# Expert-output gather folded into the residual by accumulating indirect DMAs, with per-group completion semaphores and grouped output stores

A Trainium2 kernel in raw Bass, reviewed for correctness before it was run.

## The reference

~~~python
import numpy as np
import jax
import jax.numpy as jnp
def _softmax(x, axis=-1):
    return jax.nn.softmax(x, axis=axis)
def _gelu(x):
    return jax.nn.gelu(x, approximate=True)
def _silu(x):
    return jax.nn.silu(x)
def _sigmoid(x):
    return jax.nn.sigmoid(x)
def _layernorm(x, axis=-1, eps=1e-05):
    m = jnp.mean(x, axis=axis, keepdims=True)
    v = jnp.var(x, axis=axis, keepdims=True)
    return (x - m) / jnp.sqrt(v + eps)
def _scatter_add(tgt, idx, src, axis=0):
    return tgt.at[idx].add(src)
def _segment_sum(src, seg, n):
    return jax.ops.segment_sum(src, seg, n)
kernel_name = 'mk_macaron_d1_jaxref_r4_98a085'
def setup_inputs(seed: int=0):
    np.random.seed(seed)
    _w = jnp.asarray
    def _L0_attn_setup():
        import jax, jax.numpy as jnp
        import numpy as np
        B, T = (4, 512)
        D_MODEL = 256
        N_HEADS = 8
        HEAD_DIM = 64
        KV_LRANK = 64
        def _orthogonalize_per_head(w):
            chunks = w.reshape(N_HEADS, HEAD_DIM, D_MODEL)
            def ns(m):
                A = m @ m.T
                Bm = 1.5 * jnp.eye(HEAD_DIM, dtype=m.dtype) - 0.5 * A
                return Bm @ m
            return jax.vmap(ns)(chunks).reshape(w.shape)
        key = jax.random.key(seed)
        ks = jax.random.split(key, 6)
        def lin(k, out_dim, in_dim):
            bound = 1.0 / np.sqrt(in_dim)
            return jax.random.uniform(k, (out_dim, in_dim), jnp.float32, -bound, bound)
        Wq = _orthogonalize_per_head(lin(ks[0], N_HEADS * HEAD_DIM, D_MODEL))
        return {'x': jax.random.normal(ks[1], (B, T, D_MODEL), jnp.float32), 'Wq': Wq, 'Wkv_down': lin(ks[2], KV_LRANK, D_MODEL), 'Wk_up': lin(ks[3], N_HEADS * HEAD_DIM, KV_LRANK), 'Wv_up': lin(ks[4], N_HEADS * HEAD_DIM, KV_LRANK), 'Wo': lin(ks[5], D_MODEL, N_HEADS * HEAD_DIM)}
    _L0_attn_in = _L0_attn_setup()
    def _L0_ffn_setup():
        import jax, jax.numpy as jnp
        import numpy as np
        B, S, H, I, E = (2, 1024, 256, 128, 8)
        key = jax.random.key(seed)
        ks = jax.random.split(key, 5)
        scale_h = 1.0 / np.sqrt(H)
        scale_i = 1.0 / np.sqrt(I)
        return {'hidden_states': jax.random.normal(ks[0], (B, S, H), dtype=jnp.float32), 'gate_w': jax.random.normal(ks[1], (E, H), dtype=jnp.float32) * scale_h, 'w_gate': jax.random.normal(ks[2], (E, I, H), dtype=jnp.float32) * scale_h, 'w_up': jax.random.normal(ks[3], (E, I, H), dtype=jnp.float32) * scale_h, 'w_down': jax.random.normal(ks[4], (E, H, I), dtype=jnp.float32) * scale_i}
    _L0_ffn_in = _L0_ffn_setup()
    _d = {'L0_attn_x': _L0_attn_in['x'], 'L0_attn_Wq': _L0_attn_in['Wq'], 'L0_attn_Wkv_down': _L0_attn_in['Wkv_down'], 'L0_attn_Wk_up': _L0_attn_in['Wk_up'], 'L0_attn_Wv_up': _L0_attn_in['Wv_up'], 'L0_attn_Wo': _L0_attn_in['Wo'], 'L0_ffn_gate_w': _L0_ffn_in['gate_w'], 'L0_ffn_w_gate': _L0_ffn_in['w_gate'], 'L0_ffn_w_up': _L0_ffn_in['w_up'], 'L0_ffn_w_down': _L0_ffn_in['w_down']}
    _x0 = _d['L0_attn_x']
    _d['L0_attn_x'] = jax.random.normal(jax.random.fold_in(jax.random.key(seed), 1), (4, 1024, 256), dtype=_x0.dtype)
    del _x0
    return _d
def reference(L0_attn_x, L0_attn_Wq, L0_attn_Wkv_down, L0_attn_Wk_up, L0_attn_Wv_up, L0_attn_Wo, L0_ffn_gate_w, L0_ffn_w_gate, L0_ffn_w_up, L0_ffn_w_down):
    def _L0_attn_ref(x, Wq, Wkv_down, Wk_up, Wv_up, Wo):
        import jax, jax.numpy as jnp
        import numpy as np
        B, T = (4, 512)
        D_MODEL = 256
        N_HEADS = 8
        HEAD_DIM = 64
        KV_LRANK = 64
        def _orthogonalize_per_head(w):
            chunks = w.reshape(N_HEADS, HEAD_DIM, D_MODEL)
            def ns(m):
                A = m @ m.T
                Bm = 1.5 * jnp.eye(HEAD_DIM, dtype=m.dtype) - 0.5 * A
                return Bm @ m
            return jax.vmap(ns)(chunks).reshape(w.shape)
        b, t, _ = x.shape
        q = (x @ Wq.T).reshape(b, t, N_HEADS, HEAD_DIM)
        kv_latent = x @ Wkv_down.T
        k = (kv_latent @ Wk_up.T).reshape(b, t, N_HEADS, HEAD_DIM)
        v = (kv_latent @ Wv_up.T).reshape(b, t, N_HEADS, HEAD_DIM)
        scale = HEAD_DIM ** (-0.5)
        scores = jnp.einsum('bqhd,bkhd->bhqk', q, k) * scale
        attn = jax.nn.softmax(scores, axis=-1)
        out = jnp.einsum('bhqk,bkhd->bqhd', attn, v)
        out = out.reshape(b, t, N_HEADS * HEAD_DIM)
        return out @ Wo.T
    def _L0_ffn_ref(hidden_states, gate_w, w_gate, w_up, w_down):
        import jax, jax.numpy as jnp
        import numpy as np
        B, S, H, I, E = (2, 1024, 256, 128, 8)
        b, s, h = hidden_states.shape
        x = hidden_states.reshape(-1, h)
        logits = x @ gate_w.T
        top_v = jnp.max(logits, axis=-1)
        sel = jnp.argmax(logits, axis=-1)
        rw = jax.nn.sigmoid(top_v)
        out = jnp.zeros_like(x)
        n_exp = gate_w.shape[0]
        for e in range(n_exp):
            mask = (sel == e).astype(x.dtype)
            xs = x * (rw * mask)[:, None]
            g = xs @ w_gate[e].T
            u = xs @ w_up[e].T
            out = out + u * jax.nn.silu(g) @ w_down[e].T
        return out.reshape(b, s, h)
    x = L0_attn_x
    x = x + 0.5 * _L0_ffn_ref(_layernorm(x, axis=-1), L0_ffn_gate_w, L0_ffn_w_gate, L0_ffn_w_up, L0_ffn_w_down)
    x = x + _L0_attn_ref(_layernorm(x, axis=-1), L0_attn_Wq, L0_attn_Wkv_down, L0_attn_Wk_up, L0_attn_Wv_up, L0_attn_Wo)
    x = x + 0.5 * _L0_ffn_ref(_layernorm(x, axis=-1), L0_ffn_gate_w, L0_ffn_w_gate, L0_ffn_w_up, L0_ffn_w_down)
    return x
_drawn_inputs = setup_inputs
def setup_inputs(seed=0):
    import zlib
    import numpy as np
    out = dict(_drawn_inputs(seed))
    spreads = {}
    factors = {'L0_attn_Wq': 3.989,
     'L0_attn_Wkv_down': 4.05,
     'L0_attn_Wk_up': 3.821,
     'L0_attn_Wv_up': 3.5,
     'L0_attn_Wo': 3.448}
    for name, (base, spread) in spreads.items():
        noise = np.random.default_rng([zlib.crc32(name.encode()), seed]).standard_normal(out[name].shape)
        drawn = base * np.exp(spread * noise) if base else spread * noise
        out[name] = jnp.asarray(drawn.astype(out[name].dtype))
    for name, factor in factors.items():
        out[name] = (out[name] * factor).astype(out[name].dtype)
    return out
~~~

## The kernel before

This version passed the check below.

Parts that the change does not touch are left out, as marked.

~~~python
from contextlib import ExitStack
import concourse.bass as bass
from concourse import mybir
from concourse.alu_op_type import AluOpType as ALU
ACT = mybir.ActivationFunctionType
F32 = mybir.dt.float32
BF16 = mybir.dt.bfloat16
F32R = mybir.dt.float32r
I32 = mybir.dt.int32
AX_X = mybir.AxisListType.X
ds = bass.ds
P = 128
D = 256
DC = D // P
BATCH = 4
SEQ = 1024
TOK = BATCH * SEQ
NT = TOK // P
HEADS = 8
HD = 64
PAIRS = HEADS // 2
EXPERTS = 8
INNER = 128
SLOT_TILES = NT + EXPERTS
SLOTS = SLOT_TILES * P
EPS = 1e-5
SCALE = HD ** -0.5
HALF = 512
QT = SEQ // P
KT = SEQ // P
STEPS = 2 * KT
BLOCKS = STEPS // 2
MAXES = QT * 2
LOADS = 4
LAG = 3
RING = 4
ROW_PAIRS = QT // 2
QUERY_BLOCKS = (3, 4)
ROUTER_BLOCKS = ((0, 7), (1, 0), (1, 7), (2, 0), (2, 3), (2, 4), (2, 7), (3, 0), (3, 3), (3, 4), (3, 6), (3, 7))
EARLY = len(ROUTER_BLOCKS)
MAX_PIECES = MAXES // BLOCKS
BACK = QT + ROW_PAIRS + 2
FOLD_O = (7, 4)
QUARTERS = HALF // P
PROBS = 2
def build(nc, x_in, gate_t, w_gu, w_dn, w_q, w_k, w_v, w_o_t, w_kvd, out):
    with ExitStack() as ctx:
        def sb(name, shape, dt=F32):
            return ctx.enter_context(nc.sbuf_tensor(name, shape, dt))
        sems = {}
        def sem(name):
            if name not in sems:
                sems[name] = ctx.enter_context(nc.semaphore(name))
            return sems[name]
        scaled_x = nc.dram_tensor("scaled_x", [TOK, D], F32, kind="Internal").ap()
        sorted_y = nc.dram_tensor("sorted_y", [SLOTS, D], F32, kind="Internal").ap()
# ... lines 57 to 122 left out
        ps = [ctx.enter_context(nc.psum_tensor(f"ps{i}", [P, 2, HALF], F32)) for i in range(3)]
        ps_o = ctx.enter_context(nc.psum_tensor("ps_o", [P, HALF], F32))
        ps_x = ctx.enter_context(nc.psum_tensor("ps_x", [P, HALF], F32))
# ... lines 126 to 130 left out
        out_tiles = out.rearrange("b (t p) d -> p (b t) d", p=P)
        def x_tile(t):
            return x_res[:, ds(t * D, D)] if not isinstance(t, int) else x_res[:, t * D:(t + 1) * D]
        def each(eng, n, body):
# ... lines 135 to 170 left out
        def act_transposed(act, tag):
            def body(i, first, between=None):
                for k in range(2):
                    n = 2 * i + k
# ... lines 175 to 177 left out
                    if not first:
                        act.wait_ge(sem(f"logit_{tag}"), n - 1)
                    nc.scalar.activation(x_col[:, k, :], banks[k], ACT.Copy).then_inc(sem(f"col_ready_{tag}"), 1)
            if tag == "f1":
                n = NT // LOADS // 4
# ... lines 183 to 218 left out
        def link(ins):
            link_count[0] += 1
            ins.then_inc(sem("dve_link"), 1)
            nc.vector.wait_ge(sem("dve_link"), link_count[0])
        def tile_stats(t, tag):
            nc.vector.bn_stats(stats[:, ds(t, 1), :], x_tile(t)).then_inc(sem(f"stats_{tag}"), 1)
        def dve_stats(dve, tag, t0, t1, part=0):
            dve_variance(dve, tag, t0, t1)
# ... lines 227 to 252 left out
        def dve_route(dve, tag):
# ... lines 254 to 272 left out
            nc.vector.tensor_tensor(st[:, 4, :], st[:, 4, :], st[:, 3, :], ALU.mult)
            nc.vector.tensor_tensor(st[:, 5, :], st[:, 5, :], st[:, 3, :], ALU.mult).then_inc(sem(f"scale_{tag}"), 1)
            dve.wait_ge(sem(f"ranks_{tag}"), 2)
            a, b = route_tmp(0), route_tmp(3)
# ... lines 277 to 333 left out
        def dve_tile_experts(dve, tag, ends):
# ... lines 335 to 348 left out
            for j in range(RING + LAG - 2, -1, -1):
                link(nc.vector.scalar_tensor_tensor(code, code, float(EXPERTS), digit(j), ALU.mult, ALU.add))
            nc.vector.tensor_copy(tile_experts[:, :], code).then_inc(sem(f"tile_expert_{tag}"), 1)
        def pe_tokens(pe, tag):
# ... lines 353 to 360 left out
        def act_hot_id(act, tag):
            act.wait_ge(sem(f"hot_hi_{tag}"), 1)
            nc.scalar.activation(hot_id[:, :, 1, :], hot_hi[:, :, :], ACT.Copy, scale=my_p[:, 0:1]) \
                .then_inc(sem(f"hot_id_{tag}"), 1)
        def pe_ranks(pe, tag):
# ... lines 366 to 371 left out
        def act_exp_top(act, tag):
            act.wait_ge(sem(f"top_{tag}"), 1)
            nc.scalar.activation(st[:, 3, :], st[:, 7, :], ACT.Exp, scale=-1.0).then_inc(sem(f"exp_top_{tag}"), 1)
        def act_scaled_rows(act, tag):
            act.wait_ge(sem(f"scale_{tag}"), 1)
            def body(i, first):
                for k in range(RING):
                    if not first:
                        act.wait_ge(sem(f"stored{k}_{tag}"), 16 * i)
                    for j in range(2):
                        t = 2 * (RING * i + k) + j
                        nc.scalar.activation(rows_store[:, k, j * D:(j + 1) * D], x_tile(t), ACT.Identity,
                                             bias=st[:, 5, ds(t, 1)], scale=st[:, 4, ds(t, 1)]) \
                            .then_inc(sem(f"scaled_{tag}"), 1)
            last = NT // (2 * RING) - 1
            body(0, True)
            with act.Fori(1, last) as i:
                body(i, False)
            act_hot_id(act, tag)
            body(last, False)
        def sp_scaled_rows(sp, tag):
            def body(i, first):
                for k in range(RING):
                    n = RING * i + k
                    row = n * 2 * P if first else sp.snap(n * 2 * P)
                    sp.wait_ge(sem(f"scaled_{tag}"), 2 * n + 2)
                    sp.dma_start(scaled_x[ds(row, 2 * P), :].rearrange("(j p) d -> p j d", j=2),
                                 rows_store[:, k, :].rearrange("p (j d) -> p j d", j=2)) \
                        .then_inc(sem(f"stored{k}_{tag}"), 16)
            body(0, True)
            with sp.Fori(1, NT // (2 * RING)) as i:
                body(i, False)
        def pool_sorted_rows(pool, tag):
# ... lines 405 to 407 left out
            for t in range(SLOT_TILES):
                k = t % RING
                if t >= RING:
                    pool.wait_ge(sem(f"in_turned_{tag}"), t - RING + 1)
                pool.indirect_dma_start(rows_in[:, k, :], None, scaled_x[:, :],
                                        bass.IndirectOffsetOnAxis(ap=token_of[:, t:t + 1], axis=0)) \
                    .then_inc(sem(f"in{k}_{tag}"), 16)
        def old(t, n):
# ... lines 416 to 418 left out
        def expert_tiles(eng, tile):
            for t in range(RING):
                tile(t, t % RING, False)
            with eng.Fori(0, (SLOT_TILES // RING - 2) // 2) as i:
                for h in range(2):
                    for k in range(RING):
# ... lines 425 to 427 left out
        def pe_experts(pe, tag):
            def turn(t, k):
                pe.wait_ge(sem(f"in{k}_{tag}"), 16 * (t // RING + 1) if isinstance(t, int) else (t - k) * 4 + 16)
                if old(t, 2):
                    pe.wait_ge(sem(f"rows_{tag}"), t - 1)
# ... lines 433 to 437 left out
            def load_experts(group):
                code = pe.value_load(tile_experts[0:1, ds(group, 1)], min_val=0, max_val=EXPERTS ** (RING + LAG) - 1)
                ready.append([code // EXPERTS ** j % EXPERTS for j in range(RING + LAG)])
            def gate_up(t, k, e):
# ... lines 442 to 444 left out
                for c in range(DC):
                    last = nc.tensor.matmul(banks[2 + k % 2][:, 0:2 * INNER], rows_t[:, k % 2, c * P:(c + 1) * P],
                                            gu_rows[:, ds(e * (DC * 2 * INNER) + c * 2 * INNER, 2 * INNER)],
                                            start=(c == 0), stop=(c == DC - 1))
                last.then_inc(sem(f"gate_up_{tag}"), 1)
            def turn_hidden(t, k):
                pe.wait_ge(sem(f"hid_{tag}"), t + 1)
                if old(t, 2):
                    pe.wait_ge(sem(f"hid_t_{tag}"), t - 1)
                nc.tensor.transpose(banks[4 + k % 2][:, 0:P], hid[:, k % 2, :], ident[:, :]) \
                    .then_inc(sem(f"hid_turned_{tag}"), 1)
            def down(t, k, e):
                pe.wait_ge(sem(f"hid_t_{tag}"), t + 1)
                if old(t, 2):
                    pe.wait_ge(sem(f"y_ready_{tag}"), t - 1)
                nc.tensor.matmul(banks[6 + k % 2][:, 0:D], hid_t[:, k % 2, :], dn_rows[:, ds(e * D, D)],
                                 start=True, stop=True).then_inc(sem(f"down_{tag}"), 1)
            def tile(t, k, ahead):
                if k == 0 and not ready:
                    load_experts(t // RING)
                if k == 0:
                    digits[:] = ready.pop()
                if in_range(t):
                    gate_up(t, k, digits[k + LAG])
                if in_range(t - LAG):
                    down(t - LAG, (k - LAG) % RING, digits[k])
                if k == 2 and ahead:
                    load_experts(t // RING + 1)
                if in_range(t + 2):
                    turn(t + 2, (k + 2) % RING)
                if in_range(t - 1):
                    turn_hidden(t - 1, (k - 1) % RING)
            pe.wait_ge(sem(f"experts_loaded_{tag}"), 32)
            pe.wait_ge(sem(f"tile_expert_{tag}"), 1)
            turn(0, 0)
            turn(1, 1)
            expert_tiles(pe, tile)
        def act_experts(act, tag):
            def y_out(t, k):
                act.wait_ge(sem(f"down_{tag}"), t + 1)
                if old(t, RING):
                    act.wait_ge(sem(f"y_stored{k}_{tag}"), 16 * (t // RING) if isinstance(t, int) else (t - k) * 4)
                nc.scalar.activation(y_rows[:, k, :], banks[6 + k % 2][:, 0:D], ACT.Copy) \
                    .then_inc(sem(f"y_ready_{tag}"), 1)
            def silu(t, k):
                act.wait_ge(sem(f"gate_up_{tag}"), t + 1)
                if old(t, 2):
                    act.wait_ge(sem(f"hid_{tag}"), t - 1)
                nc.scalar.activation(silu_g[:, k % 2, :], banks[2 + k % 2][:, 0:INNER], ACT.Silu) \
                    .then_inc(sem(f"silu_{tag}"), 1)
            def store(t, k):
                row = t * P if isinstance(t, int) else act.snap(t * P)
                act.wait_ge(sem(f"y_ready_{tag}"), t + 1)
                act.dma_start(sorted_y[ds(row, P), :], y_rows[:, k, :]).then_inc(sem(f"y_stored{k}_{tag}"), 16)
            def tile(t, k, ahead):
                if in_range(t):
                    silu(t, k)
                if in_range(t - LAG):
                    y_out(t - LAG, (k - LAG) % RING)
                if in_range(t - LAG - 1):
                    store(t - LAG - 1, (k - LAG - 1) % RING)
            expert_tiles(act, tile)
        def dve_experts(dve, tag):
            def copy_in(t, k):
                dve.wait_ge(sem(f"in_turned_{tag}"), t + 1)
                if old(t, 2):
                    dve.wait_ge(sem(f"gate_up_{tag}"), t - 1)
                nc.vector.tensor_copy(rows_t[:, k % 2, :], banks[k % 2][:, 0:D]).then_inc(sem(f"rows_{tag}"), 1)
            def copy_hidden(t, k):
                dve.wait_ge(sem(f"hid_turned_{tag}"), t + 1)
                if old(t, 2):
                    dve.wait_ge(sem(f"down_{tag}"), t - 1)
                nc.vector.tensor_copy(hid_t[:, k % 2, :], banks[4 + k % 2][:, 0:P]).then_inc(sem(f"hid_t_{tag}"), 1)
            def gated(t, k):
                dve.wait_ge(sem(f"silu_{tag}"), t + 1)
                if old(t, 2):
                    dve.wait_ge(sem(f"hid_turned_{tag}"), t - 1)
                nc.vector.tensor_tensor(hid[:, k % 2, :], silu_g[:, k % 2, :], banks[2 + k % 2][:, INNER:2 * INNER],
                                        ALU.mult).then_inc(sem(f"hid_{tag}"), 1)
            def tile(t, k, ahead):
                if in_range(t):
                    gated(t, k)
                if in_range(t + 2):
                    copy_in(t + 2, (k + 2) % RING)
                if in_range(t - 1):
                    copy_hidden(t - 1, (k - 1) % RING)
            copy_in(0, 0)
            copy_in(1, 1)
            expert_tiles(dve, tile)
        def pool_gather(pool, tag):
            for k in range(RING):
                pool.wait_ge(sem(f"y_stored{k}_{tag}"), 16 * (SLOT_TILES // RING))
            for t in range(NT):
                k = t % RING
                if t >= RING:
                    pool.wait_ge(sem(f"ffn_added_{tag}"), t - RING + 1)
                if tag == "f1" and t == NT // 2:
                    pool.memset(shift_row.bitcast(F32), 0.0).then_inc(sem("q_fill"), 1)
                    pool.memset(shift_ones.bitcast(F32), 0.0).then_inc(sem("q_fill"), 1)
                    pool.wait_ge(sem("q_fill"), 2)
                    for a in range(2):
                        pool.memset(shift_ones[a * HD:a * HD + 1, :].bitcast(F32), 1.0).then_inc(sem("q_fill"), 1)
                pool.indirect_dma_start(rows_back[:, k, :], None, sorted_y[:, :],
                                        bass.IndirectOffsetOnAxis(ap=slots[:, t:t + 1], axis=0)) \
                    .then_inc(sem(f"gathered{k}_{tag}"), 16)
        def dve_gathered(dve, tag, i, k):
            t = RING * i + k
            dve.wait_ge(sem(f"gathered{k}_{tag}"), 16 * i + 16)
            nc.vector.scalar_tensor_tensor(x_tile(t), rows_back[:, k, :], 0.5, x_tile(t),
                                           ALU.mult, ALU.add).then_inc(sem(f"ffn_added_{tag}"), 1)
            if tag == "f1":
                dve.wait_ge(sem(f"ffn_added_{tag}"), t + 1)
                tile_stats(t, "att")
        def dve_gather(dve):
            with dve.Fori(0, NT // RING) as i:
                for k in range(RING):
                    dve_gathered(dve, "f2", i, k)
            dve.wait_ge(sem("ffn_added_f2"), NT)
        def pe_queries(pe, slot, c, tokens, bank):
            for d in range(DC):
                last = nc.tensor.matmul(bank, w_qk[:, d, slot, :], xn_t[:, d, ds(tokens, HALF)],
                                        start=(d == 0), stop=(d == DC - 1))
            last.then_inc(sem("q_made"), 1)
        def act_queries(act, slot, c, n, bank):
            act.wait_ge(sem("q_made"), n + 1)
            nc.scalar.activation(q_hi[:, slot, c * HALF:(c + 1) * HALF], bank, ACT.Copy).then_inc(sem("q_hi"), 1)
        def dve_queries(dve, slot, c, n, bank):
            cols = slice(c * HALF, (c + 1) * HALF)
            dve.wait_ge(sem("q_hi"), n + 1)
            nc.vector.tensor_tensor(q_lo[:, slot, cols], bank, q_hi[:, slot, cols].bitcast(F32), ALU.subtract) \
                .then_inc(sem("q_lo"), 1)
        def pe_max(pe, slot, m, keys, n, first):
            qt, half = m // 2, m % 2
            if not first:
                pe.wait_ge(sem("max_taken"), n)
            for a, h in enumerate(head_rows):
                last = nc.tensor.matmul(ps_m[a], q_hi[h, slot, qt * P:(qt + 1) * P],
                                        keys[h, k_hi, half * HALF:(half + 1) * HALF], start=True, stop=True)
            last.then_inc(sem("max_scores"), 1)
        def dve_max(dve, m, n):
            dve.wait_ge(sem("max_scores"), n + 1)
            nc.vector.tensor_reduce(maxes[:, 2 * m:2 * m + 2], ps[2][:, :, :], AX_X, ALU.max) \
                .then_inc(sem("max_taken"), 1)
        def dve_shift(dve, n, u, c):
            dve.wait_ge(sem("max_taken"), n)
            cols = slice(c * QT, (c + 1) * QT)
            halves = maxes[:, c * MAXES:(c + 1) * MAXES].rearrange("p (q h a) -> p a q h", h=2, a=2)
            nc.vector.tensor_tensor(top_q[:, cols].rearrange("p (a q) -> p a q", a=2), halves[:, :, :, 0],
                                    halves[:, :, :, 1], ALU.max).then_inc(sem("shift_top"), 1)
            dve.wait_ge(sem("shift_top"), u + 1)
            if not isinstance(u, int) or u > 0:
                dve.wait_ge(sem("shift_turned"), u)
            nc.vector.tensor_scalar(shift_q[:, cols].bitcast(F32R), top_q[:, cols], -1.0, None, ALU.mult) \
                .then_inc(sem("shift_made"), 1)
        def pe_shift(pe, u, c):
            pe.wait_ge(sem("shift_made"), u + 1)
            nc.tensor.transpose(ps_x[0:QT, 0:P], shift_q[:, c * QT:(c + 1) * QT], ident[:, :]) \
                .then_inc(sem("shift_turned"), 1)
        def act_shift(act, u, c):
            act.wait_ge(sem("shift_turned"), u + 1)
            nc.scalar.activation(shift_t[:, c, :], ps_x[0:QT, 0:P], ACT.Copy).then_inc(sem("shift_copied"), 1)
        def sp_shift(sp, u, c):
            sp.wait_ge(sem("shift_copied"), u + 1)
# ... lines 608 to 611 left out
        def dve_norm_rows(dve, nb, i):
# ... lines 613 to 615 left out
            for j in range(2):
                t = QT * nb + 2 * i + j
                nc.vector.tensor_scalar(row_pairs[:, i % 2, j * D:(j + 1) * D], x_tile(t), st[:, 4, ds(t, 1)],
                                        st[:, 5, ds(t, 1)], ALU.mult, ALU.add).then_inc(sem("rows_ready"), 1)
        def act_norm_rows(act, nb, i):
            act.wait_ge(sem("rows_turned"), ROW_PAIRS * nb + i - 1)
            for j in range(2):
                t = QT * nb + 2 * i + j
                nc.scalar.activation(row_pairs[:, i % 2, j * D:(j + 1) * D], x_tile(t), ACT.Identity,
                                     bias=st[:, 5, ds(t, 1)], scale=st[:, 4, ds(t, 1)]).then_inc(sem("rows_ready"), 1)
        def pe_turn_rows(pe, nb, i, bank):
            n = ROW_PAIRS * nb + i
# ... lines 628 to 632 left out
        def act_columns(act, nb, i, bank):
            act.wait_ge(sem("rows_turned"), ROW_PAIRS * nb + i + 1)
            nc.scalar.activation(
                xn_t[:, :, ds(nb * SEQ + i * 2 * P, 2 * P)].rearrange("p c (j n) -> p c j n", j=2),
                bank.rearrange("p (j c n) -> p c j n", j=2, c=DC), ACT.Copy).then_inc(sem("columns_ready"), 1)
        def pe_latents(pe, nb, j, bank):
            for d in range(DC):
                last = nc.tensor.matmul(bank, kvd[:, d, :], xn_t[:, d, ds(nb * SEQ + j * HALF, HALF)],
                                        start=(d == 0), stop=(d == DC - 1))
            last.then_inc(sem("lat_made"), 1)
        def act_latents(act, nb, j, bank):
            act.wait_ge(sem("lat_made"), 2 * nb + j + 1)
            nc.scalar.activation(row_pairs[:, j, :], bank, ACT.Copy).then_inc(sem("lat_f"), 1)
            nc.scalar.activation(keys_next[:, 0, j * HALF:(j + 1) * HALF], bank, ACT.Copy).then_inc(sem("lat_hi"), 1)
        def dve_keys_lo(dve, nb, j, bank):
            cols = slice(j * HALF, (j + 1) * HALF)
# ... lines 649 to 662 left out
        def act_early_rows(act, n):
# ... lines 664 to 666 left out
            for j in range(2):
                t = 2 * n + j
                nc.scalar.activation(x_row[:, n % 2, j * D:(j + 1) * D], x_tile(t), ACT.Identity,
                                     bias=st[:, 5, t:t + 1], scale=st[:, 4, t:t + 1]).then_inc(sem("row_ready_f2"), 1)
        def pe_early_turn(pe, n):
            pe.wait_ge(sem("row_ready_f2"), 2 * n + 2)
# ... lines 673 to 677 left out
        def act_early_columns(act, n):
            act.wait_ge(sem("row_turned_f2"), n + 1)
            if n >= 2:
                act.wait_ge(sem("logit_f2"), n - 1)
            nc.scalar.activation(x_col[:, n % 2, :], ps_x[:, :], ACT.Copy).then_inc(sem("col_ready_f2"), 1)
        def pe_early_logits(pe, n):
            pe.wait_ge(sem("col_ready_f2"), n + 1)
# ... lines 685 to 694 left out
        def router_pair(p, d):
            return ROUTER_BLOCKS.index((p, d)) if (p, d) in ROUTER_BLOCKS else None
        STEP_B = PAIRS * STEPS
        SUM_B = PAIRS * 2 * (KT - 1)
        NORM_B = PAIRS * 2 - 1 + QUARTERS
# ... lines 700 to 880 left out
        def act_attention(act):
# ... lines 882 to 891 left out
            def batch(b):
# ... lines 893 to 897 left out
                def exps(p, s):
# ... lines 899 to 912 left out
                    dst = prob_sum[:, c, :, :] if kt == 0 else probs[kt % PROBS]
                    nc.scalar.activation(dst, ps_s[n % 2][:, :, :], ACT.Exp, scale=SCALE).then_inc(sem("exp_done"), 1)
                def copy_o(p, c):
                    act.wait_ge(sem("valued"), STEP_B * b + p * STEPS + (c + 1) * KT)
                    nc.scalar.activation(att_o[:, p, c * HALF:(c + 1) * HALF], ps_o[:, :], ACT.Copy) \
                        .then_inc(sem("o_copied"), 1)
                def copy_denominators(p, c):
                    act.wait_ge(sem("denoms"), 2 * PAIRS * b + 2 * p + c + 1)
                    if p:
                        act.wait_ge(sem("normed"), NORM_B * b + 2 * (p - 1) + c + 1)
                    nc.scalar.activation(denom[:, c, :], ps_x[:, :], ACT.Copy).then_inc(sem("den_copied"), 1)
                def before_values(p, d):
                    if not last_batch and p == 0 and d == 0:
# ... lines 926 to 977 left out
        def dve_attention(dve):
            def gathered(t):
                dve_gathered(dve, "f1", t // RING, t % RING)
            for t in range(QT):
# ... lines 982 to 986 left out
            for j in range(2):
                dve_keys_lo(dve, 0, j, banks[4 + j])
                gathered(QT + ROW_PAIRS + j)
            for j in range(2):
                dve_latent_rows(dve, 0, j, banks[4 + j])
# ... lines 992 to 995 left out
            for m in range(MAXES):
# ... lines 997 to 1001 left out
                for t in range(BACK + m * (NT - BACK) // MAXES, BACK + (m + 1) * (NT - BACK) // MAXES):
                    gathered(t)
            dve_stats(dve, "att", QT, NT, 1)
            def batch(b):
                last_batch = isinstance(b, int)
# ... lines 1007 to 1017 left out
                def normalize(p, c, first, n):
                    dve.wait_ge(sem("o_copied"), 2 * PAIRS * b + 2 * p + c + 1)
                    o = att_o[:, p, c * HALF + first:c * HALF + first + n]
                    nc.vector.tensor_tensor(o, o, denom[:, c, first:first + n], ALU.mult).then_inc(sem("normed"), 1)
                def norm_part(p, d):
                    if d == 1 and p:
                        normalize(p - 1, 0, 0, HALF)
                    if d in (2, 3) and p:
                        invert(p - 1, 1, (d - 2) * HALF // 2, HALF // 2, 4 * p if d == 3 else 0)
                    if d == 4 and p:
                        normalize(p - 1, 1, 0, HALF)
                    if d in (6, 7):
                        invert(p, 0, (d - 6) * HALF // 2, HALF // 2, 4 * p + 2 if d == 7 else 0)
                for p in range(PAIRS):
                    g = PAIRS * b + p
                    for d in range(BLOCKS):
                        todo = list(range(d * MAX_PIECES, (d + 1) * MAX_PIECES)) if max_next(p) else []
                        def pieces(n):
                            for m in todo[:n]:
# ... lines 1037 to 1042 left out
                        if last_batch and p == 0 and d == 0:
                            dve_variance(dve, "f2", 0, 2 * EARLY)
                        if last_batch and p == 0 and d == 1:
                            dve_scale(dve, "f2", 0, 2 * EARLY, 0)
                        if not last_batch and p in (1, 2) and d == 1:
                            dve_latent_rows(dve, b + 1, p - 1, ps_x[:, :])
                        norm_part(p, d)
                        if last_batch and router_pair(p, d) is not None:
                            dve_keep_logits(dve, router_pair(p, d))
                        pieces(1)
# ... lines 1053 to 1058 left out
                def add_projected(t):
                    dve.wait_ge(sem("projected"), QT * b + t + 1)
                    x = x_res[:, ds((b * QT + t) * D, D)]
                    nc.vector.tensor_tensor(x, x, ps_m[t % 2][:, 0:D], ALU.add).then_inc(sem("att_added"), 1)
                    dve.wait_ge(sem("att_added"), QT * b + t + 1)
                    tile_stats(b * QT + t, "f2")
                normalize(PAIRS - 1, 0, 0, HALF)
                for t in range(QT):
# ... lines 1067 to 1070 left out
                    add_projected(t)
            with dve.Fori(0, BATCH - 1) as b:
                batch(b)
            batch(BATCH - 1)
            dve.wait_ge(sem("att_added"), NT)
        def pool_attention(pool):
            def batch(b):
                for p in range(PAIRS):
                    for c in range(2):
                        for kt in range(1, KT):
# ... lines 1081 to 1083 left out
                            if kt == 1:
                                pool.wait_ge(sem("valued"), STEP_B * b + n)
                            else:
                                pool.wait_ge(sem("summed"), SUM_B * b + k * (KT - 1) + kt - 1)
                            t = prob_sum[:, c, :, :].rearrange("p a n -> p (a n)")
                            nc.gpsimd.tensor_tensor(t, t, probs[kt % PROBS].rearrange("p a n -> p (a n)"), ALU.add) \
                                .then_inc(sem("summed"), 1)
            with pool.Fori(0, BATCH - 1) as b:
                batch(b)
            batch(BATCH - 1)
        def sp_attention(sp):
            def batch():
                for src, dst in ((keys_next, keys_now), (latent_next, latent_now)):
                    sp.dma_start(dst[:, :, :].bitcast(F32), src[:, :, :].bitcast(F32)).then_inc(sem("batch_ready"), 16)
            sp.wait_ge(sem("lat_rows"), 2)
            batch()
            sp.wait_ge(sem("q_fill"), 4)
            sp_shift(sp, 0, 0)
            def pairs(b, last_batch):
                for p in range(PAIRS):
                    u = 2 * (PAIRS * b + p)
                    sp_shift(sp, u + 1, 1)
                    if not last_batch or p < PAIRS - 1:
                        sp_shift(sp, u + 2, 0)
            with sp.Fori(0, BATCH - 1) as b:
                pairs(b, False)
                sp.wait_ge(sem("valued"), STEP_B * b + STEP_B)
                batch()
            pairs(BATCH - 1, True)
            sp.wait_ge(sem("batch_ready"), 32 * BATCH)
            for c in range(2):
                sp.wait_ge(sem(f"shift_placed{c}"), 32 * BATCH * PAIRS)
        @block.sync
        def _(sp):
            for g in range(LOADS):
                n = NT // LOADS
                sp.dma_start(x_res[:, g * n * D:(g + 1) * n * D].rearrange("p (t d) -> p t d", d=D),
                             x_tiles[:, g * n:(g + 1) * n, :]).then_inc(sem(f"x_loaded{g}"), 16)
            sp.dma_start(gu_sb, w_gu).then_inc(sem("experts_loaded_f1"), 16)
            sp.dma_start(dn_sb, w_dn).then_inc(sem("experts_loaded_f1"), 16)
            sp_scaled_rows(sp, "f1")
            sp_attention(sp)
            sp_scaled_rows(sp, "f2")
            with sp.Fori(0, NT) as t:
                col = sp.snap(t * D)
                sp.wait_ge(sem("ffn_added_f2"), t + 1)
                sp.dma_start(out_tiles[:, ds(t, 1), :], x_res[:, ds(col, D)].unsqueeze(1)) \
                    .then_inc(sem("out_stored"), 16)
            sp.wait_ge(sem("out_stored"), 16 * NT)
        @block.gpsimd
        def _(pool):
            def mask(dst, compare, name, fill, base):
                pool.affine_select(out=base, in_=base, pattern=[[-1, P]], compare_op=compare, fill=fill,
                                   base=0, channel_multiplier=1).then_inc(sem(name), 1)
            pool.memset(ones[:, :], 1.0).then_inc(sem("filled"), 1)
            pool.memset(ident[:, :], 0.0).then_inc(sem("filled"), 1)
            pool.memset(before[:, :], 0.0).then_inc(sem("filled"), 1)
            pool.wait_ge(sem("filled"), 3)
            mask(ident, ALU.not_equal, "masks", 1.0, ident[:, :])
            mask(before, ALU.is_ge, "masks", 1.0, before[:, :])
            pool.iota(small[:, 7, :], [[-1, EXPERTS]], base=EXPERTS, channel_multiplier=0,
                      allow_small_or_imprecise_dtypes=True).then_inc(sem("masks"), 1)
            for table, pattern, slope in ((count_p, [[1, P]], 0), (row0, [[P, SLOT_TILES]], 0), (my_p, [[0, 1]], 1)):
                pool.iota(table[:, :], pattern, base=0, channel_multiplier=slope,
                          allow_small_or_imprecise_dtypes=True).then_inc(sem("tables"), 1)
            pool_sorted_rows(pool, "f1")
            pool_gather(pool, "f1")
            pool_attention(pool)
            pool.wait_ge(sem("valued"), STEP_B * BATCH)
            pool_sorted_rows(pool, "f2")
            pool_gather(pool, "f2")
        @block.vector
        def _(dve):
            for tag in ("f1", "f2"):
                dve_rows(dve, tag)
                if tag == "f1":
                    dve.wait_ge(sem("masks"), 3)
                    dve.wait_ge(sem("tables"), 3)
                ends = dve_route(dve, tag)
                dve_tile_experts(dve, tag, ends)
                dve_experts(dve, tag)
                if tag == "f1":
                    dve_attention(dve)
                else:
                    dve_gather(dve)
        @block.scalar
        def _(act):
            act.dma_start(gate_w[:, :, :], gate_t).then_inc(sem("consts_loaded"), 16)
            for half in range(2):
                act.dma_start(kvd[:, :, half * HD:(half + 1) * HD], w_kvd).then_inc(sem("consts_loaded"), 16)
            for dst, src in ((q_raw, w_q), (k_raw, w_k), (v_raw, w_v), (o_raw, w_o_t)):
                act.dma_start(dst, src).then_inc(sem("raw_loaded"), 16)
            act_std(act, "f1", 0, NT // LOADS)
            act_transposed(act, "f1")
            act_exp_top(act, "f1")
            act_scaled_rows(act, "f1")
            act_experts(act, "f1")
            for p in range(PAIRS):
                for a in range(2):
                    act.wait_ge(sem("folded"), 4 * p + 2 * a + 1)
                    nc.scalar.activation(w_qk[:, :, p, a * HD:(a + 1) * HD],
                                         banks[5 + a].rearrange("p (c n) -> p c n", c=DC)[:, :, 0:HD], ACT.Copy) \
                        .then_inc(sem("fold_copied"), 1)
                    act.wait_ge(sem("folded"), 4 * p + 2 * a + 2)
                    nc.scalar.activation(w_vo[a * HD:(a + 1) * HD, p, :], banks[FOLD_O[a]][a * HD:(a + 1) * HD, 0:D],
                                         ACT.Copy) \
                        .then_inc(sem("fold_copied"), 1)
            act_attention(act)
            act_std(act, "f2", 2 * EARLY, NT, 1)
            act_transposed(act, "f2")
            act_exp_top(act, "f2")
            act_scaled_rows(act, "f2")
            act_experts(act, "f2")
        @block.tensor
        def _(pe):
            pe.wait_ge(sem("consts_loaded"), 48)
            pe.wait_ge(sem("masks"), 3)
            pe_transposed(pe, "f1")
            pe_ranks(pe, "f1")
            pe_tokens(pe, "f1")
            pe_experts(pe, "f1")
            pe.wait_ge(sem("y_ready_f1"), SLOT_TILES)
            pe.wait_ge(sem("raw_loaded"), 64)
            for p in range(PAIRS):
# ... lines 1208 to 1218 left out
            pe_attention(pe)
            pe_transposed(pe, "f2")
            pe_ranks(pe, "f2")
            pe_tokens(pe, "f2")
            pe_experts(pe, "f2")
_OUT = ((BATCH, SEQ, D), "float32")
def kernel(L0_attn_x, L0_attn_Wq, L0_attn_Wkv_down, L0_attn_Wk_up, L0_attn_Wv_up, L0_attn_Wo,
           L0_ffn_gate_w, L0_ffn_w_gate, L0_ffn_w_up, L0_ffn_w_down):
    import numpy as np
    import concourse.bacc as bacc
    from concourse.bass_utils import run_bass_kernel_spmd
    def rows(w):
        w = np.asarray(w)
        return w.reshape(-1, P, w.shape[-1]).transpose(1, 0, 2)
    gu = np.concatenate([np.asarray(L0_ffn_w_gate), np.asarray(L0_ffn_w_up)], axis=1)
    arrays = {
        "x_in": np.asarray(L0_attn_x),
# ... lines 1236 to 1246 left out
    args = [nc.dram_tensor(name, a.shape, F32, kind="ExternalInput").ap() for name, a in arrays.items()]
    out = nc.dram_tensor("out", _OUT[0], F32, kind="ExternalOutput").ap()
# ... lines 1249 to 1252 left out
~~~

## The change

The feed-forward result is added to the residual by the gather itself: each indirect DMA reads the rows of `sorted_y` for one token tile and accumulates them into `x_tile(t)`. The factor 0.5 moves into the PSUM evacuation in `y_out`, so the stored rows are already halved. This removes 64 VectorE adds, the `rows_back` staging ring and its back-pressure. Completion is counted per group of four tiles, which also lets the final store run as eight larger DMAs instead of 32.

~~~diff
--- before.py
+++ after.py
@@ -483,9 +483,9 @@
             def y_out(t, k):
                 act.wait_ge(sem(f"down_{tag}"), t + 1)
                 if old(t, RING):
                     act.wait_ge(sem(f"y_stored{k}_{tag}"), 16 * (t // RING) if isinstance(t, int) else (t - k) * 4)
-                nc.scalar.activation(y_rows[:, k, :], banks[6 + k % 2][:, 0:D], ACT.Copy) \
+                nc.scalar.activation(y_rows[:, k, :], banks[6 + k % 2][:, 0:D], ACT.Copy, scale=0.5) \
                     .then_inc(sem(f"y_ready_{tag}"), 1)
             def silu(t, k):
                 act.wait_ge(sem(f"gate_up_{tag}"), t + 1)
                 if old(t, 2):
@@ -535,32 +535,21 @@
             for k in range(RING):
                 pool.wait_ge(sem(f"y_stored{k}_{tag}"), 16 * (SLOT_TILES // RING))
             for t in range(NT):
                 k = t % RING
-                if t >= RING:
-                    pool.wait_ge(sem(f"ffn_added_{tag}"), t - RING + 1)
                 if tag == "f1" and t == NT // 2:
                     pool.memset(shift_row.bitcast(F32), 0.0).then_inc(sem("q_fill"), 1)
                     pool.memset(shift_ones.bitcast(F32), 0.0).then_inc(sem("q_fill"), 1)
                     pool.wait_ge(sem("q_fill"), 2)
                     for a in range(2):
                         pool.memset(shift_ones[a * HD:a * HD + 1, :].bitcast(F32), 1.0).then_inc(sem("q_fill"), 1)
-                pool.indirect_dma_start(rows_back[:, k, :], None, sorted_y[:, :],
-                                        bass.IndirectOffsetOnAxis(ap=slots[:, t:t + 1], axis=0)) \
-                    .then_inc(sem(f"gathered{k}_{tag}"), 16)
+                pool.indirect_dma_start(x_tile(t), None, sorted_y[:, :],
+                                        bass.IndirectOffsetOnAxis(ap=slots[:, t:t + 1], axis=0),
+                                        compute_op=ALU.add).then_inc(sem(f"gathered{t // RING}_{tag}"), 16)
         def dve_gathered(dve, tag, i, k):
             t = RING * i + k
-            dve.wait_ge(sem(f"gathered{k}_{tag}"), 16 * i + 16)
-            nc.vector.scalar_tensor_tensor(x_tile(t), rows_back[:, k, :], 0.5, x_tile(t),
-                                           ALU.mult, ALU.add).then_inc(sem(f"ffn_added_{tag}"), 1)
-            if tag == "f1":
-                dve.wait_ge(sem(f"ffn_added_{tag}"), t + 1)
-                tile_stats(t, "att")
-        def dve_gather(dve):
-            with dve.Fori(0, NT // RING) as i:
-                for k in range(RING):
-                    dve_gathered(dve, "f2", i, k)
-            dve.wait_ge(sem("ffn_added_f2"), NT)
+            dve.wait_ge(sem(f"gathered{i}_{tag}"), 16 * RING)
+            tile_stats(t, "att")
         def pe_queries(pe, slot, c, tokens, bank):
             for d in range(DC):
                 last = nc.tensor.matmul(bank, w_qk[:, d, slot, :], xn_t[:, d, ds(tokens, HALF)],
                                         start=(d == 0), stop=(d == DC - 1))
@@ -1123,14 +1112,14 @@
             sp.dma_start(dn_sb, w_dn).then_inc(sem("experts_loaded_f1"), 16)
             sp_scaled_rows(sp, "f1")
             sp_attention(sp)
             sp_scaled_rows(sp, "f2")
-            with sp.Fori(0, NT) as t:
-                col = sp.snap(t * D)
-                sp.wait_ge(sem("ffn_added_f2"), t + 1)
-                sp.dma_start(out_tiles[:, ds(t, 1), :], x_res[:, ds(col, D)].unsqueeze(1)) \
+            for g in range(NT // RING):
+                sp.wait_ge(sem(f"gathered{g}_f2"), 16 * RING)
+                sp.dma_start(out_tiles[:, g * RING:(g + 1) * RING, :],
+                             x_res[:, g * RING * D:(g + 1) * RING * D].rearrange("p (t d) -> p t d", d=D)) \
                     .then_inc(sem("out_stored"), 16)
-            sp.wait_ge(sem("out_stored"), 16 * NT)
+            sp.wait_ge(sem("out_stored"), 16 * NT // RING)
         @block.gpsimd
         def _(pool):
             def mask(dst, compare, name, fill, base):
                 pool.affine_select(out=base, in_=base, pattern=[[-1, P]], compare_op=compare, fill=fill,
@@ -1163,10 +1152,8 @@
                 dve_tile_experts(dve, tag, ends)
                 dve_experts(dve, tag)
                 if tag == "f1":
                     dve_attention(dve)
-                else:
-                    dve_gather(dve)
         @block.scalar
         def _(act):
             act.dma_start(gate_w[:, :, :], gate_t).then_inc(sem("consts_loaded"), 16)
             for half in range(2):
~~~

## The check

The check is the build for the chip, then a run in the instruction-level simulator with its race detector on. The run must end, and the outputs must be finite and agree with the reference within bounds. The ways it can end:

A. it passes
B. a data race: two accesses to the same memory (SBUF, PSUM or DRAM) that nothing orders, a PSUM bank conflict among them
C. a semaphore race: a wait that different increments can meet, or an increment or clear that is not ordered with a wait and can change what the wait sees
D. deadlock or hang: instructions wait on each other for ever, whether the build finds the cycle, the simulator stops, or the run times out
E. NaN or inf turns up in an output or on the way
F. wrong values: finite, but they differ from the reference by more than the check allows
G. a read of memory that was never written or still holds another tile's data, or an access out of bounds
H. the build refuses the kernel: no space, an operand or instruction that the hardware rules do not allow, or a check of the builder such as low-precision accumulation
I. the chip stops the program with an error

## The review, before the run

**Accumulate against earlier users of `x_res`.** This is the first risk, because the write moves from VectorE to a Pool DMA.
- In `act_scaled_rows`, each ScalarE read increments `scaled_{tag}`. SP waits `2 * n + 2`, stores, and raises `stored{k}`. The gather of sorted rows must follow those stores.
- Everything then flows through experts to `y_stored{k}`. Pool waits `16 * (SLOT_TILES // RING)` = 160 on each of four semaphores before the first accumulate, so all 40 stores have landed.
- The statistics reads feed the scale, and the router rows feed PE, the logits and the routing tables. Both lie upstream of the same chain.
- For f2, the last writer is `add_projected`. It is followed by `att_added`, the statistics, the scale and the same chain.

**Accumulate against later readers.** VectorE waits `gathered{i}_f1 >= 64` before `tile_stats(t, "att")`. Normalised rows on ScalarE and VectorE need `st`, which comes from those statistics, so they are ordered transitively. For f2, SP waits 64 on each group before storing it.

**Counts.**
- `t // RING` gives 8 groups of 4 DMAs at 16 each, so 64 is the full total. No partial set of completions can satisfy the wait. `consts_loaded` and `raw_loaded` already use one semaphore for several DMAs in this way.
- The f1 calls cover t = 0..7, 8..11, 12..13 and then 14..31 (`BACK` = 14), so every group is awaited.
- `out_stored` receives 8 × 16 = 128, and `16 * NT // RING` is 128.

**Deadlock.** Pool no longer waits on `ffn_added`; its only wait inside the loop is its own `q_fill` at 2. VectorE waiting for a whole group cannot block Pool. No visible line still waits on `ffn_added`.

**Concurrent accumulates.** The Trainium skill's DMA page warns that another access to the same bytes during an accumulate loses data. Here up to 32 DMAs may be in flight, but each names its own 256 columns of `x_res` once. The source `sorted_y` is only read. Its next writer is the f2 store, which follows VectorE's waits on all eight f1 groups. The same waits protect `slots`.

**Hardware form.** The same page ties accumulation during DMA to GpSimd issue, and this DMA is issued there. Source and destination are F32, so nothing casts. Rows are 256 elements, and `x_tile(t)` takes its integer branch. Accumulation on the gather side through `compute_op` has no precedent in the shown code, so a builder refusal remains possible.

**Least trusted place.** The `shift_row` and `shift_ones` memsets at `t == NT // 2` used to follow `ffn_added_f1 >= 13`. That put them behind VectorE's work through `gathered(12)`, including the first `dve_keys_lo`. They now follow only `y_stored` and the issue of 16 gathers.
- Both names are used without subscripts, like `gu_sb` and `q_raw`, so they may be views over shared memory.
- Overlap with expert-phase buffers is safe, since all 40 tiles' chains end in `y_stored`.
- Overlap with the raw weights read by the `folded` matmuls would now be a race. Those declarations are hidden, and nothing shown indicates that overlap.

**Pool running ahead.** `pool_attention` may start earlier. Its first add consumes ScalarE's exponentials under waits that never involved `ffn_added`.

**Shapes.** The output view `[P, 4, D]` matches the rearranged `x_res` slice. It has the same form as the initial load.

**Semaphores.** There are eight more `gathered` names and two fewer `ffn_added` names. A net increase of six should fit.

**Numerics.** `scale=0.5` is applied for both tags and both gathers drop the multiply. Halving is exact in fp32, so the sum should match the previous one and routing should not change.

**Uninitialised reads.** The accumulate reads `x_res`, which was fully loaded long before. Gathered slots are the same ones as before.

Chances: A 76%, B 8%, C 2%, D 2%, E 1%, F 3%, G 1%, H 6%, I 1%.

Forecast: A.

## The result

The version passed the check. It also gave the right result on a Trainium2 chip.

## An earlier try

An earlier version of this change failed with a semaphore race:

~~~text
SemaphoreRace: DVE (I-2002) waits for semaphore $140 gathered0_f1 >= 16, which can be met by Pool (I-549) (incremented it to 16) and also by Pool (I-585) (incremented it to 64): on hardware the wait may pass after either.
~~~

From that version to this one:

~~~diff
--- before.py
+++ after.py
@@ -538,22 +538,22 @@
                 k = t % RING
                 if tag == "f1" and t == NT // 2:
                     pool.memset(shift_row.bitcast(F32), 0.0).then_inc(sem("q_fill"), 1)
                     pool.memset(shift_ones.bitcast(F32), 0.0).then_inc(sem("q_fill"), 1)
                     pool.wait_ge(sem("q_fill"), 2)
                     for a in range(2):
                         pool.memset(shift_ones[a * HD:a * HD + 1, :].bitcast(F32), 1.0).then_inc(sem("q_fill"), 1)
                 pool.indirect_dma_start(x_tile(t), None, sorted_y[:, :],
                                         bass.IndirectOffsetOnAxis(ap=slots[:, t:t + 1], axis=0),
-                                        compute_op=ALU.add).then_inc(sem(f"gathered{k}_{tag}"), 16)
+                                        compute_op=ALU.add).then_inc(sem(f"gathered{t // RING}_{tag}"), 16)
         def dve_gathered(dve, tag, i, k):
             t = RING * i + k
-            dve.wait_ge(sem(f"gathered{k}_{tag}"), 16 * i + 16)
+            dve.wait_ge(sem(f"gathered{i}_{tag}"), 16 * RING)
             tile_stats(t, "att")
         def pe_queries(pe, slot, c, tokens, bank):
             for d in range(DC):
                 last = nc.tensor.matmul(bank, w_qk[:, d, slot, :], xn_t[:, d, ds(tokens, HALF)],
                                         start=(d == 0), stop=(d == DC - 1))
             last.then_inc(sem("q_made"), 1)
         def act_queries(act, slot, c, n, bank):
             act.wait_ge(sem("q_made"), n + 1)
             nc.scalar.activation(q_hi[:, slot, c * HALF:(c + 1) * HALF], bank, ACT.Copy).then_inc(sem("q_hi"), 1)
@@ -1107,22 +1107,24 @@
             for g in range(LOADS):
                 n = NT // LOADS
                 sp.dma_start(x_res[:, g * n * D:(g + 1) * n * D].rearrange("p (t d) -> p t d", d=D),
                              x_tiles[:, g * n:(g + 1) * n, :]).then_inc(sem(f"x_loaded{g}"), 16)
             sp.dma_start(gu_sb, w_gu).then_inc(sem("experts_loaded_f1"), 16)
             sp.dma_start(dn_sb, w_dn).then_inc(sem("experts_loaded_f1"), 16)
             sp_scaled_rows(sp, "f1")
             sp_attention(sp)
             sp_scaled_rows(sp, "f2")
-            for t in range(NT):
-                sp.wait_ge(sem(f"gathered{t % RING}_f2"), 16 * (t // RING) + 16)
-                sp.dma_start(out_tiles[:, t:t + 1, :], x_tile(t).unsqueeze(1)).then_inc(sem("out_stored"), 16)
-            sp.wait_ge(sem("out_stored"), 16 * NT)
+            for g in range(NT // RING):
+                sp.wait_ge(sem(f"gathered{g}_f2"), 16 * RING)
+                sp.dma_start(out_tiles[:, g * RING:(g + 1) * RING, :],
+                             x_res[:, g * RING * D:(g + 1) * RING * D].rearrange("p (t d) -> p t d", d=D)) \
+                    .then_inc(sem("out_stored"), 16)
+            sp.wait_ge(sem("out_stored"), 16 * NT // RING)
         @block.gpsimd
         def _(pool):
             def mask(dst, compare, name, fill, base):
                 pool.affine_select(out=base, in_=base, pattern=[[-1, P]], compare_op=compare, fill=fill,
                                    base=0, channel_multiplier=1).then_inc(sem(name), 1)
             pool.memset(ones[:, :], 1.0).then_inc(sem("filled"), 1)
             pool.memset(ident[:, :], 0.0).then_inc(sem("filled"), 1)
             pool.memset(before[:, :], 0.0).then_inc(sem("filled"), 1)
             pool.wait_ge(sem("filled"), 3)
~~~

## Which parts matter

Each of these was run through the same check:

- the change without its part at lines 539 to 540 (from `if t >= RING:`) of the kernel before: deadlocked ("DeadlockException: Deadlock detected! / simulate(): machine quiescent with 64 timeline(s) still parked — deadlock: /   core 0 I-130: parked on SemWait { wait: SyncWait { sync_type: semaphore, id: 110, ant_name: Some("lat_rows"), wait_mode: sem_ge_imm, wait_value: Some(2), wait_reg: None }, receive_overhead_ns: 0 }")
- the change without its part at lines 547 to 562 (from `pool.indirect_dma_start(rows_back[:, k, :], None, sorted_y[:, :],`) of the kernel before: failed with a data race ("RaceCondition: Single-core race (core 0) / WRITE(arena_b) without proper synchronization with prior op WRITE(arena_b) that updates gathered0_f1 to 16, but this WRITE only waited on gathered0_f1 >= 0. Both are SDMA packets (numbered per (queue, engine) ring, over the whole run, in the order their producers registered them): prior is packets on SWDGE queue 0 (qPoolDynamic) engines 0,1,2,3,4,5,6,7,8,9,10,11,12,13,14,15 (#40 on engine 0); current is packets on SWDGE queue 0 (qPoolDynamic) engines 0,1,2,3,4,5,6,7,8,9,10,11,12,13,14,15 (#44 on engine 0): same ")
- the change without its part at lines 1127 to 1132 (from `with sp.Fori(0, NT) as t:`) of the kernel before: deadlocked ("DeadlockException: Deadlock detected! / simulate(): machine quiescent with 5 timeline(s) still parked — deadlock: /   core 0 I-10167: parked on SemWait { wait: SyncWait { sync_type: semaphore, id: 97, ant_name: Some("barrier_Pool_Activation_PE_DVE_SP_release"), wait_mode: sem_ge_imm, wait_value: Some(1), wait_reg: None }, receive_overhead_ns: 4 }")

## Why

**The semaphores.** This is the place where a small slip broke the change. The earlier try kept `gathered{k}_{tag}` with `k = t % RING`, so eight DMAs shared one semaphore, and VectorE waited `16 * i + 16`.

The old kernel made that count safe with `pool.wait_ge(sem(f"ffn_added_{tag}"), t - RING + 1)`. Before tile t was issued, VectorE had consumed tile t - 4, the previous user of that semaphore. Only one DMA was then in flight per semaphore.

Once the wait is gone, increments from several DMAs can mix. The tool reported that `gathered0_f1 >= 16` "can be met by Pool (I-549)" and "also by Pool (I-585)". The Trainium skill's page "DMA: Bandwidth & Descriptors" describes the same hazard: two DMAs in flight on one semaphore can fill each other's count.

The passing version names the semaphore `gathered{t // RING}_{tag}` and waits `16 * RING`. Each group gets 4 × 16 = 64 in all and the wait is for 64. The wait therefore passes only when all four transfers have landed, whatever their order. Both readers follow this rule: `dve_gathered` for f1 and the SP store loop for f2.

**The destination.** Dropping the back-pressure also required that the target no longer be the four-slot ring. The run with the old DMA and add restored, still without the wait, failed with a race between two writes of `arena_b`. The later write had "only waited on gathered0_f1 >= 0".

The tool numbers them #40 and #44 on engine 0. The 40 gathers of `pool_sorted_rows` come first, so these numbers fit tiles 0 and 4, which share `rows_back[:, 0, :]`. With `x_tile(t)` as the destination, each DMA of a phase owns its own 256 columns and none is reused.

**The removed counter.** Nothing increments `ffn_added` any more, so every wait on it had to go.
- With the Pool wait kept, Pool issues tiles 0 to 3 and then parks before tile 4 on `ffn_added_f1 >= 1`. VectorE passes group 0, then waits at tile 4 for group 1, which Pool has not issued. In VectorE's order, `dve_keys_lo` and `dve_latent_rows` come after that point. The reported waiter on `lat_rows` at 2 fits `sp.wait_ge(sem("lat_rows"), 2)`, further down the chain.
- With the old store loop kept, SP parks at its first `ffn_added_f2` wait and never reaches the end of its program. The reported waiter sits at the five-engine barrier.

**Order against other users of `x_res`.** Pool waits for 160 on each `y_stored{k}` before the first accumulate. All expert stores come after the reads that built the scaled rows and the routing. On the other side, VectorE's f1 calls cover tiles 0 to 31 before `batch`, so it has waited for all eight groups before `add_projected` writes `x_res`. The race detector was on and found nothing.

**Numbers.** `y_out` now halves exactly with `scale=0.5` for both tags, and the multiply by 0.5 in the old add is gone. Leaving out only the scale would add the full expert output; this was not run. `out_stored` gets 8 × 16 = 128, which equals `16 * NT // RING`.

**Not settled.** No run isolates the earlier `shift_row` and `shift_ones` memsets. Their buffers' declarations are not printed, so only the race-free pass and the right result on the chip speak for them. Nothing shown measures speed.

## On a chip

A simulator pass leaves open whether the DMA engines really add every element when many accumulating gathers are in flight; the Trainium skill's page "DMA: Bandwidth & Descriptors" reports lost writes where two accesses share bytes, and the code gives each gather of a phase its own columns. The version also gave the right result on a Trainium2 chip, but nothing shown says how many runs or inputs that covers.

## The review in hindsight

The forecast of A was right. The deciding step was the count: "`t // RING` gives 8 groups of 4 DMAs at 16 each, so 64 is the full total. No partial set of completions can satisfy the wait." That is exactly the property the earlier try lacked, and the tool stopped that try for it.

Two other steps were borne out by the runs with a part left out. "No visible line still waits on `ffn_added`" is the condition whose breach deadlocked two of them. That "each names its own 256 columns of `x_res` once" is one thing that separates this version from the one that raced on the ring.

The `shift_row` and `shift_ones` memsets were named as least trusted and left partly open, which was fair because the buffers' declarations are hidden. The check reported no race there. The doubt about a builder refusing `compute_op` on the gather was settled by the pass.

## What to carry to other kernels

When a change removes a back-pressure wait, list everything that wait protected: the buffer slots being reused, each semaphore that was safe only because one DMA was in flight on it, and any later work on the same engine that can now start earlier. With several DMAs in flight on one semaphore, check that each wait is for the full total of all the DMAs that can have incremented it by then, or give each its own semaphore. When a counter's only producer is deleted, search every engine's program for waits on it, because one left behind for a value above zero parks that engine for ever.
